# A change to a kernel

A Trainium2 kernel in Tile for eight cores. Each change is traced through the code before it is run; then its result is given, and at the end why.

## The inputs

From the reference program:

~~~python
kernel_name = 'mk_conv_preact_d2_conv_nchw512_ab1c07'
_drawn_inputs = setup_float32
def setup_float32(seed: int = 0):
    np.random.seed(seed)
    _w = jnp.asarray
    def _rec_inputs():
        import jax
        import jax.numpy as jnp
        _gk = jax.random.key(0)
        x = -0.0002928 + 1 * jax.random.normal(jax.random.fold_in(_gk, 1), (8, 512, 32, 32), jnp.float32)
        return x
    x = _rec_inputs()
    def _L0_conv_setup():
        import jax, jax.numpy as jnp
        import numpy as np
        DIM = 512
        NUM_HEADS = 8
        KEY_DIM = 64
        VALUE_DIM = 64
        key = jax.random.key(0)
        k1, k2, k3, k4, k5 = jax.random.split(key, 5)
        s = DIM ** (-0.5)
        x = jax.random.normal(k1, (8, DIM, 32, 32), dtype=jnp.float32)
        query_proj = jax.random.normal(k2, (NUM_HEADS, KEY_DIM, DIM), dtype=jnp.float32) * s
        key_proj = jax.random.normal(k3, (DIM, KEY_DIM), dtype=jnp.float32) * s
        value_proj = jax.random.normal(k4, (DIM, VALUE_DIM), dtype=jnp.float32) * s
        out_proj = jax.random.normal(k5, (DIM, NUM_HEADS, VALUE_DIM), dtype=jnp.float32) * s
        return {'x': x, 'query_proj': query_proj, 'key_proj': key_proj, 'value_proj': value_proj, 'out_proj': out_proj}
    _L0_conv_all = _L0_conv_setup()
    _L0_conv_in = {k: v for k, v in _L0_conv_all.items() if k in ('query_proj', 'key_proj', 'value_proj', 'out_proj', )}
    del _L0_conv_all
    def _L1_conv_setup():
        import jax, jax.numpy as jnp
        import numpy as np
        key = jax.random.key(0)
        k1, k2, k3, k4, k5 = jax.random.split(key, 5)
        B, Cin, H, W = (64, 512, 28, 28)
        Cout, Rout, Rin, KH, KW = (512, 128, 128, 3, 3)
        scale = 0.05
        return {'x': jax.random.normal(k1, (B, Cin, H, W), dtype=jnp.float32), 'first_factor': jax.random.normal(k2, (Rin, Cin), dtype=jnp.float32) * scale, 'core_tensor': jax.random.normal(k3, (Rout, Rin, KH, KW), dtype=jnp.float32) * scale, 'last_factor': jax.random.normal(k4, (Cout, Rout), dtype=jnp.float32) * scale, 'bias': jax.random.normal(k5, (Cout,), dtype=jnp.float32) * scale}
    _L1_conv_all = _L1_conv_setup()
    _L1_conv_in = {k: v for k, v in _L1_conv_all.items() if k in ('first_factor', 'core_tensor', 'last_factor', 'bias', )}
    del _L1_conv_all
    return {
        "x": x,
        "L0_conv_query_proj": _L0_conv_in["query_proj"],
        "L0_conv_key_proj": _L0_conv_in["key_proj"],
        "L0_conv_value_proj": _L0_conv_in["value_proj"],
        "L0_conv_out_proj": _L0_conv_in["out_proj"],
        "L1_conv_first_factor": _L1_conv_in["first_factor"],
        "L1_conv_core_tensor": _L1_conv_in["core_tensor"],
        "L1_conv_last_factor": _L1_conv_in["last_factor"],
        "L1_conv_bias": _L1_conv_in["bias"],
    }
def setup_float32(seed=0):
    import zlib
    import numpy as np
    out = dict(_drawn_inputs(seed))
    spreads = {}
    factors = {}
    for name, (base, spread) in spreads.items():
        noise = np.random.default_rng([zlib.crc32(name.encode()), seed]).standard_normal(out[name].shape)
        drawn = base * np.exp(spread * noise) if base else spread * noise
        out[name] = jnp.asarray(drawn.astype(out[name].dtype))
    for name, factor in factors.items():
        out[name] = (out[name] * factor).astype(out[name].dtype)
    return out
def setup_inputs():
    return {k: jnp.asarray(v).astype(jnp.bfloat16) for k, v in setup_float32(0).items()}
~~~

## The kernel

This version passes the check below.

~~~python
import numpy as np
from contextlib import ExitStack
import ml_dtypes
import concourse.bass as bass
import concourse.tile as tile
from concourse import mybir
from concourse.libnrt import (
    PhysicalAddress,
    get_dma_mask_from_physical,
    logical_to_physical_core_id,
)
F32 = mybir.dt.float32
BF16 = mybir.dt.bfloat16
ACT = mybir.ActivationFunctionType
ALU = mybir.AluOpType
def input_shard_spec():
    return {"x": (("core_a", "core_b", "hbm"), None, None, None)}
def kernel(tc: tile.TileContext, ins: dict, outs: list) -> None:
    nc = tc.nc
    out = outs[0]
    x = ins["x"][0].rearrange("(t p) h w -> p t (h w)", p=128)
    wq = ins["L0_conv_query_proj"].rearrange("h k d -> (h k) d").rearrange("(c p) d -> p c d", p=128)
    wk = ins["L0_conv_key_proj"].rearrange("(t p) k -> p t k", p=128)
    wv = ins["L0_conv_value_proj"].rearrange("(t p) k -> p t k", p=128)
    wo = ins["L0_conv_out_proj"].rearrange("d h v -> d (h v)").rearrange("(t p) e -> p t e", p=128)
    ff = ins["L1_conv_first_factor"]
    core = ins["L1_conv_core_tensor"].rearrange("p q a b -> p q (a b)")
    lf = ins["L1_conv_last_factor"].rearrange("(t p) r -> p t r", p=128)
    bias = ins["L1_conv_bias"].rearrange("(t p) -> p t", p=128)
    ident_np = np.eye(128, dtype=np.float32).astype(ml_dtypes.bfloat16)
    group_np = np.kron(np.eye(8), np.full((16, 16), 1.0 / 16)).astype(np.float32)
    ident_d = nc.inline_tensor(ident_np, name="ident_c")
    group_d = nc.inline_tensor(group_np, name="group_c")
    with (
        tc.tile_pool(name="const", bufs=1) as cp,
        tc.tile_pool(name="pp", bufs=3) as pp,
        tc.tile_pool(name="small", bufs=4) as sp,
        tc.tile_pool(name="psM", bufs=2, space=bass.MemoryType.PSUM) as psM,
        ExitStack() as tail_pools,
    ):
        loop_pools = ExitStack()
        psS = loop_pools.enter_context(tc.tile_pool(name="psS", bufs=2, space=bass.MemoryType.PSUM))
        psO = loop_pools.enter_context(tc.tile_pool(name="psO", bufs=1, space=bass.MemoryType.PSUM))
        fixed = tc.manual_schedule(
            engines={mybir.EngineType.PE, mybir.EngineType.Activation, mybir.EngineType.DVE}
        )
        fixed.__enter__()
        res = cp.tile([128, 8, 2, 2, 2, 512], BF16, name="res")
        collective = tc.collective(replica_groups=[list(range(8))], shared_outs=[res[:]], sems=8)
        cc_ = collective.__enter__()
        x_sb = cp.tile([128, 4, 1024], BF16, name="x_sb")
        for t in (0, 2):
            nc.sync.dma_start(out=x_sb[:, t, :], in_=x[:, t, :])
            nc.scalar.dma_start(out=x_sb[:, t + 1, :], in_=x[:, t + 1, :])
        nc.scalar.preload_act_table_set("natural_log_exp_and_others")
        group = cp.tile([128, 128], F32, name="group")
        nc.sync.dma_start(out=group[:], in_=group_d[:, :])
        ident = cp.tile([128, 128], BF16, name="ident")
        nc.sync.dma_start(out=ident[:], in_=ident_d[:, :])
        wq_n = cp.tile([128, 4, 512], BF16, name="wq_n")
        for cols in (slice(0, 256), slice(256, 512)):
            nc.sync.dma_start(out=wq_n[:, :, cols], in_=wq[:, :, cols])
        wkk = cp.tile([128, 4, 128], BF16, name="wkk")
        nc.sync.dma_start(out=wkk[:, :, 0:64], in_=wk)
        wv_n = cp.tile([128, 4, 64], BF16, name="wv_n")
        nc.sync.dma_start(out=wv_n[:], in_=wv)
        wo_n = cp.tile([128, 4, 512], BF16, name="wo_n")
        nc.sync.dma_start(out=wo_n[:], in_=wo)
        ff_n = cp.tile([128, 512], BF16, name="ff_n")
        nc.sync.dma_start(out=ff_n[:], in_=ff[:, :])
        lf_n = cp.tile([128, 4, 128], BF16, name="lf_n")
        nc.sync.dma_start(out=lf_n[:], in_=lf)
        core_n = cp.tile([128, 128, 9], BF16, name="core_n")
        nc.sync.dma_start(out=core_n[:], in_=core)
        bias_b = cp.tile([128, 4], BF16, name="bias_b")
        with nc.allow_non_contiguous_dma(reason="512 bias words"):
            nc.sync.dma_start(out=bias_b[:], in_=bias)
        warm = cp.tile([128, 512], BF16, name="warm")
        nc.vector.memset(warm[:], 0.0)
        pw = psM.tile([128, 512], F32, name="pw", tag="m")
        def keep_warm(k):
            for _ in range(k):
                nc.tensor.matmul(pw[:], lhsT=warm[:, 0:128], rhs=warm[:], start=True, stop=True)
        eps = cp.tile([128, 1], F32, name="eps")
        nc.vector.memset(eps[:], 1e-5)
        v_sb = cp.tile([128, 8, 65], BF16, name="v_sb")
        nc.gpsimd.memset(v_sb[:, :, 64:65], 1.0)
        half_group = cp.tile([128, 128], F32, name="half_group")
        nc.gpsimd.tensor_scalar(out=half_group[:], in0=group[:], scalar1=0.5, scalar2=None, op0=ALU.mult)
        rpad = cp.tile([128, 34, 34], BF16, name="rpad")
        nc.gpsimd.memset(rpad[:], 0.0)
        nc.gpsimd.tensor_copy(out=wkk[:, :, 64:128], in_=wkk[:, :, 0:64])
        bias_sb = cp.tile([128, 4], F32, name="bias_sb")
        nc.gpsimd.tensor_copy(out=bias_sb[:], in_=bias_b[:])
        def stats_dve(st, pieces, name):
            bn = sp.tile([128, len(pieces), 6], F32, name="bn_" + name)
            for j, piece in enumerate(pieces):
                nc.vector.bn_stats(out=bn[:, j, :], in_=piece)
            nc.vector.bn_aggr(out=st, in_=bn[:])
            nc.vector.scalar_tensor_tensor(
                out=st[:, 1:2], in0=st[:, 0:1], scalar=st[:, 0:1], in1=st[:, 1:2], op0=ALU.mult, op1=ALU.add
            )
        def stats_act(st, src, copy, name):
            junk = pp.tile([128, 1024], BF16, name="junk", bufs=2)
            n = src.shape[-1]
            nc.scalar.activation(
                out=junk[:, 0:n], in_=src, func=ACT.Square, scale=1.0 / 32.0, accum_out=st[:, 1:2]
            )
            if copy is None:
                junk = pp.tile([128, 1024], BF16, name="junk", bufs=2)
                nc.scalar.activation(
                    out=junk[:, 0:n], in_=src, func=ACT.Copy, scale=1.0 / 1024.0, accum_out=st[:, 0:1]
                )
            else:
                nc.scalar.activation(out=copy, in_=src, func=ACT.Copy, accum_out=st[:, 0:1])
        def variance(ps, k, name):
            var = sp.tile([128, k], F32, name="var_" + name)
            for i in range(k):
                nc.vector.tensor_scalar(
                    out=var[:, i:i + 1], in0=ps[:, i, 0:1], scalar1=ps[:, i, 0:1], scalar2=ps[:, i, 1:2],
                    op0=ALU.mult, op1=ALU.subtract,
                )
            mean = sp.tile([128, k], F32, name="mean_" + name)
            nc.vector.tensor_copy(out=mean[:], in_=ps[:, :, 0])
            return mean, var
        def inverse_deviation(var, k, name):
            scale = sp.tile([128, k], F32, name="scale_" + name)
            nc.scalar.activation(out=scale[:], in_=var[:], func=ACT.Ln, scale=-1.0, bias=eps[:])
            nc.scalar.activation(out=scale[:], in_=scale[:], func=ACT.Exp, scale=-0.5)
            return scale
        def normalise(out, src, mean, scale):
            nc.vector.tensor_scalar(out=out, in0=src, scalar1=mean, scalar2=scale, op0=ALU.subtract, op1=ALU.mult)
        stats1 = cp.tile([128, 4, 2], F32, name="stats1")
        stats1b = cp.tile([128, 2], F32, name="stats1b")
        stats_act(stats1[:, 1, :], x_sb[:, 1, :], None, "a")
        stats_act(stats1b, x_sb[:, 3, 512:1024], None, "a")
        stats_dve(stats1[:, 0, :], [x_sb[:, 0, 0:512], x_sb[:, 0, 512:1024]], "a")
        stats_dve(stats1[:, 2, :], [x_sb[:, 2, 0:512], x_sb[:, 2, 512:1024]], "a")
        stats_dve(stats1[:, 3, :], [x_sb[:, 3, 0:512]], "a3")
        wqT = cp.tile([128, 4, 512], BF16, name="wqT")
        woT = cp.tile([128, 4, 512], BF16, name="woT")
        ffT = cp.tile([128, 4, 128], BF16, name="ffT")
        lfT = cp.tile([128, 4, 128], BF16, name="lfT")
        coreT = cp.tile([128, 9, 128], BF16, name="coreT")
        keep_warm(17)
        pq16 = psS.tile([128, 4, 512], BF16, name="ps")
        def transpose_wq(t):
            for c in range(4):
                nc.tensor.transpose(pq16[:, t, c * 128:(c + 1) * 128], wq_n[:, c, t * 128:(t + 1) * 128], ident[:])
        for t in range(2):
            transpose_wq(t)
        ps1 = psM.tile([128, 4, 2], F32, name="ps1", tag="m")
        nc.tensor.matmul(ps1[:, 0:3, :], lhsT=group[:], rhs=stats1[:, 0:3, :], start=True, stop=True)
        nc.tensor.matmul(ps1[:, 3, :], lhsT=group[:], rhs=stats1b[:], start=True, stop=False)
        nc.tensor.matmul(ps1[:, 3, :], lhsT=half_group[:], rhs=stats1[:, 3, :], start=False, stop=True)
        for t in range(2):
            nc.scalar.copy(out=wqT[:, t, :], in_=pq16[:, t, :])
        mean1, var1 = variance(ps1, 4, "a")
        scale1 = inverse_deviation(var1, 4, "a")
        for t in range(2, 4):
            transpose_wq(t)
        nc.scalar.copy(out=wqT[:, 2:4, :], in_=pq16[:, 2:4, :])
        keep_warm(3)
        xn = cp.tile([128, 4, 1024], BF16, name="xn")
        for t in range(4):
            normalise(xn[:, t, 0:512], x_sb[:, t, 0:512], mean1[:, t:t + 1], scale1[:, t:t + 1])
        ones = cp.tile([128, 1], F32, name="ones")
        nc.gpsimd.memset(ones[:], 1.0)
        good = cp.tile([128, 2, 4], F32, name="good")
        nc.gpsimd.memset(good[:], 0.0)
        kk = cp.tile([128, 1024], BF16, name="kk")
        q_sb = cp.tile([128, 4, 1024], BF16, name="q_sb")
        shift = cp.tile([128, 1], F32, name="shift")
        mean_x = sp.tile([128, 4], F32, name="mean_x")
        nc.gpsimd.tensor_copy(out=mean_x[:, 0:3], in_=stats1[:, 0:3, 0])
        nc.gpsimd.tensor_scalar(
            out=mean_x[:, 3:4], in0=stats1[:, 3, 0:1], scalar1=0.5, scalar2=stats1b[:, 0:1], op0=ALU.mult, op1=ALU.add
        )
        nc.gpsimd.tensor_tensor(out=mean_x[:], in0=mean_x[:], in1=mean1[:], op=ALU.subtract)
        mean_xn = sp.tile([128, 4], BF16, name="mean_xn")
        nc.gpsimd.tensor_tensor(out=mean_xn[:], in0=mean_x[:], in1=scale1[:], op=ALU.mult)
        early = psS.tile([128, 2, 512], F32, name="ps")
        def project_key_mean():
            for t in range(4):
                nc.tensor.matmul(
                    early[:, 0, 0:1], lhsT=wkk[:, t, :], rhs=mean_xn[:, t:t + 1], start=t == 0, stop=t == 3
                )
            nc.scalar.activation(out=shift[:], in_=early[:, 0, 0:1], func=ACT.Copy, scale=-1.0)
        def project_k(j):
            pk = psM.tile([128, 512], F32, name="pk", tag="m")
            for t in range(4):
                nc.tensor.matmul(pk[:], lhsT=wkk[:, t, :], rhs=xn[:, t, j * 512:(j + 1) * 512], start=t == 0, stop=t == 3)
                if t < 3:
                    yield
            if j == 0:
                nc.scalar.activation(out=kk[:, 0:256], in_=pk[:, 0:256], func=ACT.Identity, bias=shift[:])
            first = 256 if j == 0 else 0
            nc.vector.tensor_scalar(
                out=kk[:, j * 512 + first:(j + 1) * 512], in0=pk[:, first:512], scalar1=shift[:], scalar2=None,
                op0=ALU.add,
            )
        def project_q_pair(g, u):
            pq = psM.tile([128, 2, 256], F32, name="pq", tag="m")
            cols = slice(u * 256, (u + 1) * 256)
            for i in range(2):
                for t in range(4):
                    c = 2 * g + i
                    nc.tensor.matmul(
                        pq[:, i, :], lhsT=wqT[:, t, c * 128:(c + 1) * 128], rhs=xn[:, t, cols],
                        start=t == 0, stop=t == 3,
                    )
                    if t % 2 == 1 and (i, t) != (1, 3):
                        yield
            nc.vector.tensor_copy(out=q_sb[:, 2 * g:2 * g + 2, cols], in_=pq[:])
        def project_first_q():
            for c in range(2):
                pq = psM.tile([128, 256], F32, name="pq0", tag="m") if c == 0 else early[:, 1, 0:256]
                for t in range(4):
                    nc.tensor.matmul(
                        pq[:], lhsT=wqT[:, t, c * 128:(c + 1) * 128], rhs=xn[:, t, 0:256], start=t == 0, stop=t == 3
                    )
                if c == 0:
                    nc.scalar.copy(out=q_sb[:, c, 0:256], in_=pq[:])
                else:
                    nc.vector.tensor_copy(out=q_sb[:, c, 0:256], in_=pq[:])
        def project_q(c, j):
            pq = psM.tile([128, 512], F32, name="pqj", tag="m")
            for t in range(4):
                nc.tensor.matmul(
                    pq[:], lhsT=wqT[:, t, c * 128:(c + 1) * 128], rhs=xn[:, t, j * 512:(j + 1) * 512],
                    start=t == 0, stop=t == 3,
                )
                if t < 3:
                    yield
            nc.vector.tensor_copy(out=q_sb[:, c, j * 512:(j + 1) * 512], in_=pq[:])
        def project_v(half):
            pv = psM.tile([128, 4, 64], F32, name="pv", tag="m")
            for i in range(4):
                m = half * 4 + i
                for t in range(4):
                    nc.tensor.matmul(
                        pv[:, i, :], lhsT=xn[:, t, m * 128:(m + 1) * 128], rhs=wv_n[:, t, :],
                        start=t == 0, stop=t == 3,
                    )
                if i == 1:
                    yield
            nc.vector.tensor_copy(out=v_sb[:, half * 4:half * 4 + 4, 0:64], in_=pv[:])
        def run(gen):
            for _ in gen:
                pass
        def factor_weights(turned, part):
            pt = psM.tile([128, 4, 128], BF16, name="ptw", tag="m")
            for t in range(4):
                nc.tensor.transpose(pt[:, t, :], part(t), ident[:])
            nc.vector.tensor_copy(out=turned[:], in_=pt[:])
            return
            yield
        def conv_weights(part):
            first = part * 3
            pt = psM.tile([128, 3, 128], BF16, name="ptc", tag="m")
            for i in range(3):
                nc.tensor.transpose(pt[:, i, :], core_n[:, :, first + i], ident[:])
            nc.vector.tensor_copy(out=coreT[:, first:first + 3, :], in_=pt[:])
            return
            yield
        x1 = cp.tile([128, 4, 1024], BF16, name="x1")
        xn2 = cp.tile([128, 4, 1024], BF16, name="xn2")
        stats2 = cp.tile([128, 4, 2], F32, name="stats2")
        steps = [(u, g, m) for u in range(4) for g in range(2) for m in range(8)]
        scores = {}
        now = 0
        def emit_scores(s):
            u, g, m = s
            ps = psS.tile([128, 2, 512], F32, name="ps")
            for cc in range(2):
                for e in range(2):
                    nc.tensor.matmul(
                        ps[:, e, cc * 256:(cc + 1) * 256],
                        lhsT=kk[e * 64:(e + 1) * 64, m * 128:(m + 1) * 128],
                        rhs=q_sb[e * 64:(e + 1) * 64, 2 * g + cc, u * 256:(u + 1) * 256], start=True, stop=True,
                    )
            scores[s] = ps
        def transpose_o(o_sb, oT, g):
            pt = psM.tile([128, 512], BF16, name="pto", tag="m")
            for cc in range(2):
                for i in range(2):
                    nc.tensor.transpose(
                        pt[:, (cc * 2 + i) * 128:(cc * 2 + i + 1) * 128],
                        o_sb[:, cc * 2 + i, :, :].rearrange("p e v -> p (e v)"), ident[:]
                    )
            nc.vector.tensor_copy(out=oT[:, 2 * g:2 * g + 2, :].rearrange("p c n -> p (c n)"), in_=pt[:])
            return
            yield
        def project_out(oT, u, par):
            px = psM.tile([128, 512], F32, name="px", tag="m")
            for c in range(4):
                nc.tensor.matmul(px[:], lhsT=oT[:, c, par::2], rhs=woT[:, c, :], start=c == 0, stop=c == 3)
                if c < 3:
                    yield
            cols = slice(par * 512, (par + 1) * 512)
            nc.vector.tensor_tensor(out=x1[:, u, cols], in0=px[:], in1=x_sb[:, u, cols], op=ALU.add)
            if par == 1:
                stats_dve(stats2[:, u, :], [x1[:, u, 0:512], x1[:, u, 512:1024]], "b")
                if u < 2:
                    add_extra(norm2(u), now + 2, now + 6)
        def norm2(u):
            ps = psM.tile([128, 1, 2], F32, name="ps2", tag="m")
            nc.tensor.matmul(ps[:, 0, :], lhsT=group[:], rhs=stats2[:, u, :], start=True, stop=True)
            mean2, var2 = variance(ps, 1, "b")
            def rest():
                scale2 = inverse_deviation(var2, 1, "b")
                normalise(xn2[:, u, :], x1[:, u, :], mean2[:, 0:1], scale2[:, 0:1])
            side.setdefault(now + 2, []).append(rest)
            return
            yield
        queue = []
        side = {}
        ended = [-1, -1]
        def add_extra(gen, ready, soft, hard=10000):
            queue.append([False, ready, soft, hard, gen])
        def run_extras(n, budget):
            while queue:
                due = any(item[3] <= n for item in queue)
                if budget <= 0 and not due:
                    return
                items = [item for item in queue if item[0]]
                if not items:
                    items = [item for item in queue if item[1] <= n]
                    if not due and ended[-2] >= n:
                        return
                if not items:
                    return
                item = min(items, key=lambda it: (it[3] > n, it[2]))
                item[0] = True
                budget -= 1
                if next(item[4], "end") == "end":
                    queue.remove(item)
                    ended.append(n)
        project_key_mean()
        run(project_k(0))
        project_first_q()
        for t in range(4):
            normalise(xn[:, t, 512:1024], x_sb[:, t, 512:1024], mean1[:, t:t + 1], scale1[:, t:t + 1])
        def evacuate_wo(c):
            nc.vector.tensor_copy(out=woT[:, c, :], in_=po16[:, c, :])
        po16 = psO.tile([128, 4, 512], BF16, name="po")
        for c in range(4):
            for t in range(4):
                nc.tensor.transpose(po16[:, c, t * 128:(t + 1) * 128], wo_n[:, t, c * 128:(c + 1) * 128], ident[:])
        for c in range(4):
            side.setdefault(1 + c, []).append(lambda c=c: evacuate_wo(c))
        emit_scores(steps[0])
        emit_scores(steps[1])
        run(project_k(1))
        add_extra(project_q_pair(1, 0), 0, 3, 4)
        add_extra(project_v(0), 0, 5, 5)
        add_extra(project_v(1), 0, 6, 6)
        add_extra(project_q_pair(0, 1), 0, 10, 12)
        add_extra(project_q_pair(1, 1), 0, 16, 20)
        for c in range(4):
            add_extra(project_q(c, 1), 0, (23, 25, 27, 29)[c], 28 if c < 2 else 36)
        for part in range(3):
            add_extra(conv_weights(part), 0, (44, 48, 52)[part])
        add_extra(factor_weights(ffT, lambda t: ff_n[:, t * 128:(t + 1) * 128]), 0, 40)
        add_extra(factor_weights(lfT, lambda t: lf_n[:, t, :]), 0, 42)
        outputs = {}
        def divide(po, o_sb, first, count):
            po4 = po[:, :, 0:260].rearrange("p e (i v) -> p e i v", v=65)
            nc.vector.tensor_tensor(
                out=o_sb[:, first:first + count].rearrange("p i e v -> p e i v"),
                in0=po4[:, :, first:first + count, 0:64],
                in1=rec_of[id(po)][:, :, first:first + count].unsqueeze(3).to_broadcast([128, 2, count, 64]),
                op=ALU.mult,
            )
        rec_of = {}
        quad_out = []
        def reciprocals(po):
            po4 = po[:, :, 0:260].rearrange("p e (i v) -> p e i v", v=65)
            rec = sp.tile([128, 2, 4], F32, name="rec")
            nc.vector.reciprocal(out=rec[:], in_=po4[:, :, :, 64])
            rec_of[id(po)] = rec
            nc.vector.scalar_tensor_tensor(
                out=good[:], in0=po4[:, :, :, 64], scalar=1e30, in1=good[:], op0=ALU.is_le, op1=ALU.add
            )
        def finish_quad(u, g, n):
            po = outputs.pop((u, g))
            reciprocals(po)
            o_sb = pp.tile([128, 4, 2, 64], BF16, name="o_sb", bufs=2)
            divide(po, o_sb, 0, 4)
            if g == 0:
                outputs[u] = pp.tile([128, 4, 256], BF16, name="oT", bufs=2)
            oT = outputs[u]
            if u == 3:
                quad_out.append(o_sb)
                return
            add_extra(transpose_o(o_sb, oT, g), n + 2, n + 8)
            if g == 1:
                add_extra(project_out(oT, u, 0), n + 3, n + (24 if u < 2 else 6))
                add_extra(project_out(oT, u, 1), n + 3, n + (25 if u < 2 else 7))
        def accumulate(step, half, p, first, last):
            u, g, m = step
            if first:
                outputs[u, g] = psO.tile([128, 2, 512], F32, name="po")
            po = outputs[u, g]
            for i in range(4):
                for r in range(2):
                    e = half ^ r
                    rows = slice(r * 64, (r + 1) * 64)
                    nc.tensor.matmul(
                        po[:, e, i * 65:(i + 1) * 65], lhsT=p[rows, e, i * 128:(i + 1) * 128], rhs=v_sb[rows, m, :],
                        start=first and i == 0, stop=last and i == 3, skip_group_check=True,
                    )
        def accumulate_whole(step, p):
            u, g, m = step
            if m == 0:
                outputs[u, g] = psO.tile([128, 2, 512], F32, name="po")
            po = outputs[u, g]
            for e in range(2):
                for i in range(4):
                    nc.tensor.matmul(
                        po[:, e, i * 65:(i + 1) * 65], lhsT=p[:, e, i * 128:(i + 1) * 128], rhs=v_sb[:, m, :],
                        start=m == 0 and i == 0, stop=m == 7 and i == 3, skip_group_check=True,
                    )
        halved = 7
        plan = {}
        for quad in range(8):
            base = 8 * quad
            own = steps[base:base + 8]
            if quad < halved:
                first = quad % 2
                order = [(base + 7, first, range(0, 4)), (base + 8, first, range(4, 8)),
                         (base + 11, 1 - first, range(0, 4)), (base + 12, 1 - first, range(4, 8))]
                for phase, half, ms in order:
                    plan.setdefault(phase, []).extend((own[m], half) for m in ms)
            else:
                for m in range(8):
                    plan.setdefault(base + max(m, 5), []).append((own[m], None))
        probs = {}
        for n in range(len(steps)):
            now = n
            s = steps[n]
            p = pp.tile([128, 2, 512], BF16, name="p", bufs=14)
            nc.scalar.activation(out=p[:], in_=scores.pop(s)[:], func=ACT.Exp)
            probs[s] = p
            for fn in side.pop(n, ()):
                fn()
            if n + 2 < len(steps):
                emit_scores(steps[n + 2])
            for step, half in plan.get(n, ()):
                u, g, m = step
                if half is None:
                    accumulate_whole(step, probs.pop(step))
                    finished = m == 7
                else:
                    second = half != (2 * u + g) % 2
                    accumulate(step, half, probs[step], m == 0 and not second, m == 7 and second)
                    if second:
                        probs.pop(step)
                    finished = m == 7 and second
                if finished and n < len(steps) - 1:
                    finish_quad(u, g, n)
            if n == 61:
                run_extras(1000, 1000)
                assert not queue
            elif n < 7 or n % 8 in (1, 2, 5, 6):
                run_extras(n, 2)
            elif n in (59, 60):
                run_extras(n, 1)
            if n == 62:
                oT = outputs[3]
                pt = psS.tile([128, 2, 1024], BF16, name="ps")
                for i in range(4):
                    nc.tensor.transpose(
                        pt[:, 0, i * 128:(i + 1) * 128], quad_out[0][:, i].rearrange("p e v -> p (e v)"), ident[:]
                    )
                nc.vector.tensor_copy(out=oT[:, 0:2, :].rearrange("p c n -> p (c n)"), in_=pt[:, 0, 0:512])
            if n == 62:
                px3 = [psM.tile([128, 512], F32, name="px3", tag="m") for _ in range(2)]
                for par in range(2):
                    nc.tensor.matmul(
                        px3[par][:], lhsT=ident[:], rhs=x_sb[:, 3, par * 512:(par + 1) * 512], start=True, stop=False
                    )
        assert not queue and not probs and not side
        po = outputs.pop((3, 1))
        oT = outputs.pop(3)
        reciprocals(po)
        o_sb = pp.tile([128, 4, 2, 64], BF16, name="o_sb", bufs=2)
        divide(po, o_sb, 0, 2)
        divide(po, o_sb, 2, 2)
        loop_pools.close()
        psT = tail_pools.enter_context(tc.tile_pool(name="psT", bufs=4, space=bass.MemoryType.PSUM))
        def bank(dtype=F32):
            return psT.tile([128, 2048 // mybir.dt.size(dtype)], dtype, name="bank")
        def r_part(pr, j, t):
            nc.tensor.matmul(
                pr[j][:], lhsT=ffT[:, t, :], rhs=xn2[:, t, j * 512:(j + 1) * 512], start=t == 0, stop=t >= 2,
                skip_group_check=t == 3,
            )
        def out_part(par, c):
            nc.tensor.matmul(px3[par][:], lhsT=oT[:, c, par::2], rhs=woT[:, c, :], start=False, stop=c == 3)
        def group_mean(pairs, name):
            ps = bank()
            for i, (weights, st) in enumerate(pairs):
                nc.tensor.matmul(ps[:, 0:2], lhsT=weights[:], rhs=st, start=i == 0, stop=i == len(pairs) - 1)
            return variance(ps[:, 0:2].unsqueeze(1), 1, name)
        for c in range(2):
            out_part(0, c)
        turned = []
        for cc in range(2):
            turned.append(bank(BF16))
            for i in range(2):
                nc.tensor.transpose(
                    turned[cc][:, i * 128:(i + 1) * 128],
                    o_sb[:, cc * 2 + i, :, :].rearrange("p e v -> p (e v)"), ident[:]
                )
        for c in range(2):
            out_part(1, c)
        nc.scalar.copy(out=oT[:, 2, :], in_=turned[0][:, 0:256])
        nc.vector.tensor_copy(out=oT[:, 3, :], in_=turned[1][:, 0:256])
        mean_2, var_2 = group_mean([(group, stats2[:, 2, :])], "u")
        scale_2 = inverse_deviation(var_2, 1, "u")
        ps_good = bank()
        nc.tensor.matmul(ps_good[0:1, 0:8], lhsT=ones[:], rhs=good[:].rearrange("p e i -> p (e i)"), start=True, stop=True)
        rows_good = sp.tile([1, 1], F32, name="rows_good")
        nc.vector.tensor_reduce(out=rows_good[:], in_=ps_good[0:1, 0:8], axis=mybir.AxisListType.X, op=ALU.add)
        unsafe = cp.tile([1, 1], mybir.dt.int32, name="unsafe")
        nc.vector.tensor_scalar(out=unsafe[:], in0=rows_good[:], scalar1=8192.0, scalar2=None, op0=ALU.is_lt)
        for par in range(2):
            for c in (2, 3):
                out_part(par, c)
        tail_a = sp.tile([128, 2], F32, name="tail_a")
        tail_b = sp.tile([128, 2], F32, name="tail_b")
        stats_act(tail_a, px3[0][:], None, "t")
        normalise(xn2[:, 2, :], x1[:, 2, :], mean_2[:, 0:1], scale_2[:, 0:1])
        stats_dve(tail_b, [px3[1][:]], "t")
        nc.scalar.copy(out=x1[:, 3, 0:512], in_=px3[0][:])
        pr = [psT.tile([128, 512], F32, name="pr", bufs=2) for _ in range(2)]
        for j in range(2):
            for t in range(2):
                r_part(pr, j, t)
        mean2, var2 = group_mean([(group, tail_a[:]), (half_group, tail_b[:])], "t")
        for j in range(2):
            r_part(pr, j, 2)
        dummy = bank()
        for _ in range(3):
            nc.tensor.matmul(dummy[:], lhsT=warm[:, 0:128], rhs=warm[:], start=True, stop=True)
        nc.vector.tensor_copy(out=x1[:, 3, 512:1024], in_=px3[1][:])
        scale2 = inverse_deviation(var2, 1, "t")
        for j in range(2):
            cols = slice(j * 512, (j + 1) * 512)
            normalise(xn2[:, 3, cols], x1[:, 3, cols], mean2[:, 0:1], scale2[:, 0:1])
        y_sb = cp.tile([128, 1024], BF16, name="y_sb")
        mine = [[cp.tile([128, 2, 512], BF16, name=f"mine{j}{h}") for h in range(2)] for j in range(2)]
        def residual(j):
            pz = []
            for d in range(4):
                pz.append(bank())
                nc.tensor.matmul(
                    pz[d][:], lhsT=ident[:], rhs=x1[:, d, j * 512:(j + 1) * 512], start=True, stop=False
                )
            return pz
        def convolve(j):
            py = psM.tile([128, 512], F32, name="py", tag="m")
            for a in range(9):
                dy, dx = a // 3, a % 3
                nc.tensor.matmul(
                    py[:], lhsT=coreT[:, a, :], rhs=rpad[:, 16 * j + dy:16 * j + dy + 16, dx:dx + 32],
                    start=a == 0, stop=a == 8,
                )
            nc.scalar.copy(out=y_sb[:, j * 512:(j + 1) * 512], in_=py[:])
        def last_factor(j, pz):
            cols = slice(j * 512, (j + 1) * 512)
            for d in range(4):
                nc.tensor.matmul(pz[d][:], lhsT=lfT[:, d, :], rhs=y_sb[:, cols], start=False, stop=True)
                dst = mine[j][d // 2][:, d % 2, :]
                if d % 2 == 0:
                    nc.vector.tensor_scalar(
                        out=dst, in0=pz[d][:], scalar1=bias_sb[:, d:d + 1], scalar2=None, op0=ALU.add
                    )
                else:
                    nc.scalar.activation(out=dst, in_=pz[d][:], func=ACT.Identity, bias=bias_sb[:, d:d + 1])
        def factored_convolution(pr):
            for j in range(2):
                r_part(pr, j, 3)
            nc.vector.tensor_copy(out=rpad[:, 1:17, 1:33], in_=pr[0][:].rearrange("p (a b) -> p a b", b=32))
            nc.scalar.copy(out=rpad[:, 17:33, 1:33], in_=pr[1][:].rearrange("p (a b) -> p a b", b=32))
            pz = residual(0)
            convolve(0)
            last_factor(0, pz)
            convolve(1)
            pz = residual(1)
            last_factor(1, pz)
        redo = nc.values_load(unsafe[0:1, 0:1], min_val=0, max_val=1)
        fixed.__exit__(None, None, None)
        with tc.If(redo != 0, preferred_fallthrough_block=False):
            with tc.For_i(0, 4096, 128) as at:
                q_rows = pp.tile([128, 128], BF16, name="q_rows", bufs=1)
                nc.vector.tensor_copy(out=q_rows[:], in_=q_sb[:].rearrange("p c n -> p (c n)")[:, bass.ds(at, 128)])
                o_rows = pp.tile([128, 2, 64], BF16, name="o_rows", bufs=1)
                for e in range(2):
                    rows = slice(e * 64, e * 64 + 64)
                    halves = [bank(), bank()]
                    top = sp.tile([128, 3], F32, name="top")
                    for j in range(2):
                        nc.tensor.matmul(
                            halves[j][:], lhsT=q_rows[rows, :], rhs=kk[rows, j * 512:(j + 1) * 512],
                            start=True, stop=True,
                        )
                        nc.vector.tensor_reduce(
                            out=top[:, j:j + 1], in_=halves[j][:], axis=mybir.AxisListType.X, op=ALU.max
                        )
                    nc.vector.tensor_scalar(
                        out=top[:, 2:3], in0=top[:, 0:1], scalar1=top[:, 1:2], scalar2=-1.0, op0=ALU.max, op1=ALU.mult
                    )
                    p_row = pp.tile([128, 1024], BF16, name="p_row", bufs=1)
                    for j in range(2):
                        nc.scalar.activation(
                            out=p_row[:, j * 512:(j + 1) * 512], in_=halves[j][:], func=ACT.Exp, bias=top[:, 2:3]
                        )
                    turned_p = bank(BF16)
                    for m in range(8):
                        nc.tensor.transpose(
                            turned_p[:, m * 128:(m + 1) * 128], p_row[:, m * 128:(m + 1) * 128], ident[:]
                        )
                    p_col = pp.tile([128, 1024], BF16, name="p_col", bufs=1)
                    nc.vector.tensor_copy(out=p_col[:], in_=turned_p[:])
                    po_row = bank()
                    for m in range(8):
                        nc.tensor.matmul(
                            po_row[:, 0:65], lhsT=p_col[:, m * 128:(m + 1) * 128], rhs=v_sb[:, m, :],
                            start=m == 0, stop=m == 7,
                        )
                    rec_row = sp.tile([128, 1], F32, name="rec_row")
                    nc.vector.reciprocal(out=rec_row[:], in_=po_row[:, 64:65])
                    nc.vector.tensor_scalar(
                        out=o_rows[:, e, :], in0=po_row[:, 0:64], scalar1=rec_row[:, 0:1], scalar2=None, op0=ALU.mult
                    )
                turned_o = bank(BF16)
                nc.tensor.transpose(turned_o[:, 0:128], o_rows[:].rearrange("p e v -> p (e v)"), ident[:])
                nc.vector.tensor_copy(
                    out=xn[:].rearrange("p c n -> p (c n)")[:, bass.ds(at, 128)], in_=turned_o[:, 0:128]
                )
            for u in range(4):
                for par in range(2):
                    px = bank()
                    for c in range(4):
                        nc.tensor.matmul(
                            px[:], lhsT=xn[:, c, u * 256 + par:(u + 1) * 256:2], rhs=woT[:, c, :],
                            start=c == 0, stop=c == 3,
                        )
                    cols = slice(par * 512, (par + 1) * 512)
                    nc.vector.tensor_tensor(out=x1[:, u, cols], in0=px[:], in1=x_sb[:, u, cols], op=ALU.add)
                stats_dve(stats2[:, u, :], [x1[:, u, 0:512], x1[:, u, 512:1024]], "b")
                mean_f, var_f = group_mean([(group, stats2[:, u, :])], "f")
                scale_f = inverse_deviation(var_f, 1, "f")
                normalise(xn2[:, u, :], x1[:, u, :], mean_f[:, 0:1], scale_f[:, 0:1])
            for t in range(3):
                r_part(pr, 0, t)
                r_part(pr, 1, t)
        fixed = tc.manual_schedule(
            engines={mybir.EngineType.PE, mybir.EngineType.Activation, mybir.EngineType.DVE}
        )
        fixed.__enter__()
        factored_convolution(pr)
        fixed.__exit__(None, None, None)
        groups = {"own": (1,), "across": (4, 5), "beside": (2, 3), "corner": (6, 7)}
        sems = {}
        for g, ranks in groups.items():
            for j in range(2):
                sems[g, j] = cc_.sems[len(sems)]
        group_of = {r: g for g, ranks in groups.items() for r in ranks}
        for j, h in ((0, 0), (0, 1), (1, 0), (1, 1)):
            for arm in tc.SwitchCoreId([mybir.EngineType.Pool, mybir.EngineType.SP], n=256):
                rank = arm.logical % 8
                base = arm.logical - rank
                phys0 = logical_to_physical_core_id(base, arm.node_id_4)
                if rank:
                    pa = PhysicalAddress.from_phys(phys0)
                    cc_.remote_dma(
                        res[:, rank, j, h], mine[j][h][:], remote_sem=sems[group_of[rank], j], pid=pa.pnc,
                        routing_id=pa.rid, dma_engine_mask=get_dma_mask_from_physical(arm.pa.phys, phys0),
                    )
                    continue
                def store(engine, r, j, first, count, src):
                    engine.dma_start(
                        out=out[r, first * 128:(first + count) * 128, 16 * j:16 * j + 16].rearrange(
                            "(d p) h w -> p d (h w)", p=128
                        ),
                        in_=src,
                    )
                def receive(engine, g, j):
                    ranks = groups[g]
                    count = sum(
                        get_dma_mask_from_physical(
                            logical_to_physical_core_id(base + r, arm.node_id_4), phys0
                        ).bit_count()
                        for r in ranks
                    )
                    cc_.wait_inc(sems[g, j], 2 * count, acquire=[res[:, ranks[0]:ranks[-1] + 1, j]])
                    for r in ranks:
                        store(engine, r, j, 0, 4, res[:, r, j].rearrange("p h d n -> p (h d) n"))
                if (j, h) == (0, 0):
                    cc_.wait_entry_barrier(synchronizes=[res[:]])
                store(nc.sync, 0, j, 2 * h, 2, mine[j][h][:])
                if (j, h) == (0, 1):
                    receive(nc.sync, "own", 0)
                if (j, h) == (1, 1):
                    receive(nc.sync, "across", 0)
                    receive(nc.gpsimd, "beside", 0)
                    receive(nc.sync, "own", 1)
                    receive(nc.gpsimd, "corner", 0)
                    receive(nc.sync, "across", 1)
                    receive(nc.gpsimd, "beside", 1)
                    receive(nc.gpsimd, "corner", 1)
        collective.__exit__(None, None, None)
~~~

## The check

Each version is built for the chip and then run in the instruction-level simulator with its race detector on. The run must end, and the outputs must be finite and agree with the reference within bounds. A version can fail by a data race, a semaphore race, a deadlock, NaN or inf, wrong values, a read of memory that it has not written, or a refusal by the build. The simulator fills memory that was never written with NaN and refuses most reads of bytes that still belong to an earlier tile. Tile gives a tile its slot at its first write; tiles of one tag take their slots in the order in which the code first writes them, while other ready work may be reordered; a deadlock over slots is found when the kernel is built.

## Change 1, to the kernel above

~~~diff
--- before.py
+++ after.py
@@ -114,14 +114,18 @@
             else:
                 nc.scalar.activation(out=copy, in_=src, func=ACT.Copy, accum_out=st[:, 0:1])
         def variance(ps, k, name):
+            mean = sp.tile([128, k], F32, name="mean_" + name)
             var = sp.tile([128, k], F32, name="var_" + name)
-            for i in range(k):
+            if k == 1:
                 nc.vector.tensor_scalar(
-                    out=var[:, i:i + 1], in0=ps[:, i, 0:1], scalar1=ps[:, i, 0:1], scalar2=ps[:, i, 1:2],
+                    out=var[:], in0=ps[:, 0, 0:1], scalar1=ps[:, 0, 0:1], scalar2=ps[:, 0, 1:2],
                     op0=ALU.mult, op1=ALU.subtract,
                 )
-            mean = sp.tile([128, k], F32, name="mean_" + name)
-            nc.vector.tensor_copy(out=mean[:], in_=ps[:, :, 0])
+                nc.vector.tensor_copy(out=mean[:], in_=ps[:, :, 0])
+            else:
+                nc.vector.tensor_copy(out=mean[:], in_=ps[:, :, 0])
+                nc.vector.tensor_tensor(out=var[:], in0=mean[:], in1=mean[:], op=ALU.mult)
+                nc.vector.tensor_tensor(out=var[:], in0=var[:], in1=ps[:, :, 1], op=ALU.subtract)
             return mean, var
         def inverse_deviation(var, k, name):
             scale = sp.tile([128, k], F32, name="scale_" + name)
@@ -139,8 +143,8 @@
         stats_dve(stats1[:, 3, :], [x_sb[:, 3, 0:512]], "a3")
         wqT = cp.tile([128, 4, 512], BF16, name="wqT")
         woT = cp.tile([128, 4, 512], BF16, name="woT")
-        ffT = cp.tile([128, 4, 128], BF16, name="ffT")
-        lfT = cp.tile([128, 4, 128], BF16, name="lfT")
+        ffT = cp.tile([128, 512], BF16, name="ffT")
+        lfT = cp.tile([128, 512], BF16, name="lfT")
         coreT = cp.tile([128, 9, 128], BF16, name="coreT")
         keep_warm(17)
         pq16 = psS.tile([128, 4, 512], BF16, name="ps")
@@ -162,8 +166,11 @@
         nc.scalar.copy(out=wqT[:, 2:4, :], in_=pq16[:, 2:4, :])
         keep_warm(3)
         xn = cp.tile([128, 4, 1024], BF16, name="xn")
-        for t in range(4):
-            normalise(xn[:, t, 0:512], x_sb[:, t, 0:512], mean1[:, t:t + 1], scale1[:, t:t + 1])
+        def normalise_x(cols):
+            for t in range(4):
+                normalise(xn[:, t, cols], x_sb[:, t, cols], mean1[:, t:t + 1], scale1[:, t:t + 1])
+        normalise_x(slice(0, 256))
+        normalise_x(slice(256, 512))
         ones = cp.tile([128, 1], F32, name="ones")
         nc.gpsimd.memset(ones[:], 1.0)
         good = cp.tile([128, 2, 4], F32, name="good")
@@ -186,19 +193,18 @@
                     early[:, 0, 0:1], lhsT=wkk[:, t, :], rhs=mean_xn[:, t:t + 1], start=t == 0, stop=t == 3
                 )
             nc.scalar.activation(out=shift[:], in_=early[:, 0, 0:1], func=ACT.Copy, scale=-1.0)
-        def project_k(j):
-            pk = psM.tile([128, 512], F32, name="pk", tag="m")
+        def project_k(first, end):
+            pk = psM.tile([128, end - first], F32, name="pk", tag="m")
             for t in range(4):
-                nc.tensor.matmul(pk[:], lhsT=wkk[:, t, :], rhs=xn[:, t, j * 512:(j + 1) * 512], start=t == 0, stop=t == 3)
+                nc.tensor.matmul(pk[:], lhsT=wkk[:, t, :], rhs=xn[:, t, first:end], start=t == 0, stop=t == 3)
                 if t < 3:
                     yield
-            if j == 0:
-                nc.scalar.activation(out=kk[:, 0:256], in_=pk[:, 0:256], func=ACT.Identity, bias=shift[:])
-            first = 256 if j == 0 else 0
-            nc.vector.tensor_scalar(
-                out=kk[:, j * 512 + first:(j + 1) * 512], in0=pk[:, first:512], scalar1=shift[:], scalar2=None,
-                op0=ALU.add,
-            )
+            if first == 0:
+                nc.scalar.activation(out=kk[:, first:end], in_=pk[:], func=ACT.Identity, bias=shift[:])
+            else:
+                nc.vector.tensor_scalar(
+                    out=kk[:, first:end], in0=pk[:], scalar1=shift[:], scalar2=None, op0=ALU.add
+                )
         def project_q_pair(g, u):
             pq = psM.tile([128, 2, 256], F32, name="pq", tag="m")
             cols = slice(u * 256, (u + 1) * 256)
@@ -248,11 +254,11 @@
         def run(gen):
             for _ in gen:
                 pass
-        def factor_weights(turned, part):
-            pt = psM.tile([128, 4, 128], BF16, name="ptw", tag="m")
-            for t in range(4):
-                nc.tensor.transpose(pt[:, t, :], part(t), ident[:])
-            nc.vector.tensor_copy(out=turned[:], in_=pt[:])
+        def turn_weights(turned, parts):
+            pt = psM.tile([128, 512], BF16, name="ptw", tag="m")
+            for t, part in enumerate(parts):
+                nc.tensor.transpose(pt[:, t * 128:(t + 1) * 128], part, ident[:])
+            nc.vector.tensor_copy(out=turned, in_=pt[:])
             return
             yield
         def conv_weights(part):
@@ -318,40 +324,34 @@
         ended = [-1, -1]
         def add_extra(gen, ready, soft, hard=10000):
             queue.append([False, ready, soft, hard, gen])
-        def run_extras(n, budget):
+        def run_extras(n, room):
+            used = 0.0
             while queue:
                 due = any(item[3] <= n for item in queue)
-                if budget <= 0 and not due:
-                    return
+                if used + piece > room and not due:
+                    return used
                 items = [item for item in queue if item[0]]
                 if not items:
                     items = [item for item in queue if item[1] <= n]
                     if not due and ended[-2] >= n:
-                        return
+                        return used
                 if not items:
-                    return
+                    return used
                 item = min(items, key=lambda it: (it[3] > n, it[2]))
                 item[0] = True
-                budget -= 1
+                used += piece
                 if next(item[4], "end") == "end":
                     queue.remove(item)
                     ended.append(n)
+            return used
         project_key_mean()
-        run(project_k(0))
+        run(project_k(0, 256))
         project_first_q()
-        for t in range(4):
-            normalise(xn[:, t, 512:1024], x_sb[:, t, 512:1024], mean1[:, t:t + 1], scale1[:, t:t + 1])
-        def evacuate_wo(c):
-            nc.vector.tensor_copy(out=woT[:, c, :], in_=po16[:, c, :])
-        po16 = psO.tile([128, 4, 512], BF16, name="po")
-        for c in range(4):
-            for t in range(4):
-                nc.tensor.transpose(po16[:, c, t * 128:(t + 1) * 128], wo_n[:, t, c * 128:(c + 1) * 128], ident[:])
-        for c in range(4):
-            side.setdefault(1 + c, []).append(lambda c=c: evacuate_wo(c))
+        run(project_k(256, 512))
+        normalise_x(slice(512, 1024))
         emit_scores(steps[0])
         emit_scores(steps[1])
-        run(project_k(1))
+        run(project_k(512, 1024))
         add_extra(project_q_pair(1, 0), 0, 3, 4)
         add_extra(project_v(0), 0, 5, 5)
         add_extra(project_v(1), 0, 6, 6)
@@ -361,8 +361,11 @@
             add_extra(project_q(c, 1), 0, (23, 25, 27, 29)[c], 28 if c < 2 else 36)
         for part in range(3):
             add_extra(conv_weights(part), 0, (44, 48, 52)[part])
-        add_extra(factor_weights(ffT, lambda t: ff_n[:, t * 128:(t + 1) * 128]), 0, 40)
-        add_extra(factor_weights(lfT, lambda t: lf_n[:, t, :]), 0, 42)
+        for c in range(4):
+            columns = slice(c * 128, (c + 1) * 128)
+            add_extra(turn_weights(woT[:, c, :], [wo_n[:, t, columns] for t in range(4)]), 0, 13 + c)
+        add_extra(turn_weights(ffT[:], [ff_n[:, t * 128:(t + 1) * 128] for t in range(4)]), 0, 40)
+        add_extra(turn_weights(lfT[:], [lf_n[:, t, :] for t in range(4)]), 0, 42)
         outputs = {}
         def divide(po, o_sb, first, count):
             po4 = po[:, :, 0:260].rearrange("p e (i v) -> p e i v", v=65)
@@ -385,15 +388,15 @@
         def finish_quad(u, g, n):
             po = outputs.pop((u, g))
             reciprocals(po)
-            o_sb = pp.tile([128, 4, 2, 64], BF16, name="o_sb", bufs=2)
+            o_sb = pp.tile([128, 4, 2, 64], BF16, name="o_sb", bufs=4)
             divide(po, o_sb, 0, 4)
             if g == 0:
-                outputs[u] = pp.tile([128, 4, 256], BF16, name="oT", bufs=2)
+                outputs[u] = pp.tile([128, 4, 256], BF16, name="oT", bufs=3)
             oT = outputs[u]
             if u == 3:
                 quad_out.append(o_sb)
                 return
-            add_extra(transpose_o(o_sb, oT, g), n + 2, n + 8)
+            add_extra(transpose_o(o_sb, oT, g), n + 2, n + 5, n + 14)
             if g == 1:
                 add_extra(project_out(oT, u, 0), n + 3, n + (24 if u < 2 else 6))
                 add_extra(project_out(oT, u, 1), n + 3, n + (25 if u < 2 else 7))
@@ -435,6 +438,9 @@
             else:
                 for m in range(8):
                     plan.setdefault(base + max(m, 5), []).append((own[m], None))
+        exp_time, score_time, switch_time, half_time, latency, piece = 0.904, 0.26, 0.105, 0.133, 0.2, 0.265
+        pe = 2 * score_time + 1.2
+        exp_end = [score_time + latency + exp_time, score_time + latency + 2 * exp_time]
         probs = {}
         for n in range(len(steps)):
             now = n
@@ -446,6 +452,8 @@
                 fn()
             if n + 2 < len(steps):
                 emit_scores(steps[n + 2])
+                pe = max(pe, exp_end[n] + latency / 2) + score_time
+                exp_end.append(max(exp_end[n + 1], pe + latency) + exp_time)
             for step, half in plan.get(n, ()):
                 u, g, m = step
                 if half is None:
@@ -459,13 +467,16 @@
                     finished = m == 7 and second
                 if finished and n < len(steps) - 1:
                     finish_quad(u, g, n)
+            pe += half_time / 2 * sum(1 if half is not None else 2 for _, half in plan.get(n, ()))
             if n == 61:
-                run_extras(1000, 1000)
+                run_extras(20000, 0.0)
                 assert not queue
-            elif n < 7 or n % 8 in (1, 2, 5, 6):
-                run_extras(n, 2)
-            elif n in (59, 60):
-                run_extras(n, 1)
+            elif n < 59:
+                room = exp_end[n + 2] - score_time - latency - 2 * switch_time - pe
+                used = run_extras(n, room if n < 7 or room > 3 * piece else 0.0)
+                pe += used + 2 * switch_time * (used > 0)
+            elif n < 61:
+                run_extras(n, piece)
             if n == 62:
                 oT = outputs[3]
                 pt = psS.tile([128, 2, 1024], BF16, name="ps")
@@ -484,7 +495,7 @@
         po = outputs.pop((3, 1))
         oT = outputs.pop(3)
         reciprocals(po)
-        o_sb = pp.tile([128, 4, 2, 64], BF16, name="o_sb", bufs=2)
+        o_sb = pp.tile([128, 4, 2, 64], BF16, name="o_sb", bufs=4)
         divide(po, o_sb, 0, 2)
         divide(po, o_sb, 2, 2)
         loop_pools.close()
@@ -493,7 +504,7 @@
             return psT.tile([128, 2048 // mybir.dt.size(dtype)], dtype, name="bank")
         def r_part(pr, j, t):
             nc.tensor.matmul(
-                pr[j][:], lhsT=ffT[:, t, :], rhs=xn2[:, t, j * 512:(j + 1) * 512], start=t == 0, stop=t >= 2,
+                pr[j][:], lhsT=ffT[:, t * 128:(t + 1) * 128], rhs=xn2[:, t, j * 512:(j + 1) * 512], start=t == 0, stop=t >= 2,
                 skip_group_check=t == 3,
             )
         def out_part(par, c):
@@ -571,7 +582,7 @@
         def last_factor(j, pz):
             cols = slice(j * 512, (j + 1) * 512)
             for d in range(4):
-                nc.tensor.matmul(pz[d][:], lhsT=lfT[:, d, :], rhs=y_sb[:, cols], start=False, stop=True)
+                nc.tensor.matmul(pz[d][:], lhsT=lfT[:, d * 128:(d + 1) * 128], rhs=y_sb[:, cols], start=False, stop=True)
                 dst = mine[j][d // 2][:, d % 2, :]
                 if d % 2 == 0:
                     nc.vector.tensor_scalar(
~~~

### Trace

1. Hunks in order.
 - `variance`: `mean_*` and `var_*` (pool `small`); for k = 4 one copy and two `tensor_tensor`; k = 1 keeps its old form.
 - `ffT`, `lfT`: shape `[128, 512]` instead of `[128, 4, 128]`.
 - `normalise_x(cols)`: `xn` columns 0:256, 256:512, later 512:1024.
 - `project_k(first, end)`: PSUM tag `m`, `kk`, ScalarE for first = 0, otherwise VectorE.
 - `turn_weights` replaces `factor_weights`; tag `m`, 2-D bf16 tile.
 - `run_extras(n, room)`: a time budget, returns `used`.
 - Prologue: `po16` and `evacuate_wo` removed, `project_k` split in three.
 - Four `woT` extras added, soft 13..16; `ffT`/`lfT` extras reworded.
 - `o_sb` bufs 2 to 4, `oT` bufs 2 to 3, `transpose_o` soft n+5 and hard n+14.
 - Timing constants, `pe`, `exp_end`, `room`; the flush at n = 61.
 - `r_part`, `last_factor`: slices of the 2-D weights.

2. `variance`, k = 4. Is the sign kept? The old result was `mean*mean - E2`; the new one squares `mean` into `var`, then subtracts `ps[:, :, 1]`. That is the negative variance again, and `Ln` has `scale=-1.0, bias=eps`. Shapes are all [128,4]. Operands: the first `tensor_tensor` has two SBUF inputs starting at partition 0, the second has one SBUF and one PSUM input. The Trainium skill's PSUM page allows VectorE at most one PSUM tensor input, which holds here. The in-place `var` is element for element. The three VectorE operations chain read-after-write; the tiles are pool tiles, so their dependencies are tracked and semaphores are generated. `mean` is written before `var` reads it.

3. Prologue `xn` and `kk`. Who writes each range before it is read?
 - `project_k(0, 256)` and `project_first_q` read `xn` 0:256, written by the first `normalise_x`.
 - `project_k(256, 512)` reads what the second wrote.
 - `project_k(512, 1024)` comes after `normalise_x(slice(512, 1024))`.
 - `emit_scores(steps[0])` and `steps[1]` need `kk` 0:256 and `q_sb` c = 0, 1, columns 0:256; all were emitted earlier.
 - `steps[2]`, emitted at n = 0, needs `kk` 256:384, also earlier.
 - `shift` is written in `project_key_mean` before both kinds of `kk` evacuation.

4. Do the slots of that prologue form a cycle under fixed engine order? Tag `m`, two slots, in first-write order: `pw`, `ps1`, pk(0:256), `pq0`, pk(256:512), pk(512:1024). pk(0:256) takes a slot after the last `keep_warm(3)` or after `variance` has read `ps1`; `normalise_x` needs only `mean1`/`scale1`. pk(256:512) follows the ScalarE read of pk(0:256); the last one follows the ScalarE copy of `pq0`. In `psS`, `pq16` is released by the `wqT` copies, and `early` by `shift` and the VectorE copy of c = 1; all precede the exps on their queues. VectorE's order is normalise 0:512, the q copy, `kk` 256:512, normalise 512:1024; none waits on a PE instruction placed after one that waits for it. No cycle appears.

5. `project_k` width: pk is `[128, 256]`, 1 KiB, inside one bank; the ScalarE bias and VectorE scalar are [128,1]. Both engines write fp32-computed values to SBUF.

6. `run_extras` names. `piece` is assigned in `kernel` after the function is defined; is it bound at the first call? The first call is at n = 0, after `exp_time, ..., piece = ...`. Every exit returns `used`, so `used > 0` compares a number. `exp_end` starts with two entries and gets index n+2 at trip n, before `exp_end[n + 2]` is read; the last such read is n = 58, index 60. In bounds.

7. Could small `room` leave a producer unemitted before its consumer? The due test bypasses room: `if used + piece > room and not due`. `run_extras` is called on every n through 61.
 - `project_q_pair(1, 0)`, hard 4; `steps[8]` is emitted at n = 6.
 - `project_v(0)`, hard 5, and `project_v(1)`, hard 6; first accumulations at n = 7 (m 0..3) and n = 8 (m 4..7).
 - `project_q_pair(0, 1)`, hard 12; `steps[16]` at n = 14. `(1, 1)`, hard 20; `steps[24]` at n = 22.
 - `project_q(0..1, 1)`, hard 28; `steps[32]` at n = 30. c = 2, 3, hard 36; `steps[40]` at n = 38.
 A started generator is finished first, but the loop continues while anything is due, so each deadline is met within its trip.

8. `woT` has no hard deadline. Can `project_out` be emitted before the turns? `project_out` for u = 0 is added at n = 20 with soft 44, 45 and hard 10000. The choice is `(it[3] > n, it[2])`; `woT` turns have ready 0 and soft 13..16, so among items not due they always go before `project_out`. At the flush all are due and soft still decides. Every `project_out` therefore follows the four turns. The same key puts `transpose_o` (n+5) before `project_out` (n+6 at the least), including u = 2: soft 57 against 58. The tail reads `woT`, `ffT`, `lfT` and `coreT` after `assert not queue`.

9. The flush: `run_extras(20000, 0.0)`. Hard 10000 is at most 20000, so everything is due and zero room does not matter. A late `project_out(oT, 1, 1)` adds `norm2` with ready 63, which passes `item[1] <= n`; its `rest` goes to `side[63]`, popped at n = 63, so both asserts hold. At n = 59, 60 the test `0.265 > 0.265` is false once, giving one piece.

10. Tags under delay. `o_sb`: quads are divided at 12, 20, 28, 36, 44, 52, 60, then the tail. The fifth reuses the first's slot at 44, and its transposes are emitted by n = 26. `oT`: three slots, u = 3 first written at n = 62, after the flush has emitted every read of u = 0. `po` is now alone in `psO`: the first accumulation of a quad is at base+7, the previous quad's divide at base+4; for quad 7, 61 against 60. Only one generator is in progress at once, so `px` holds one `m` slot and no other extra takes the second out of turn. `px3` takes both at n = 62 with the queue empty.

11. `turn_weights`: `pt[:, t*128:(t+1)*128]` is the transpose of `wo_n[:, t, columns]`, as `po16[:, c, ...]` was. The bf16 output is unit step, even runs, one 1 KiB region. The flattened `ffT[:, t*128:...]` matches the old `ffT[:, t, :]`; `lfT` likewise, and no 3-D use remains.

12. Space: `o_sb` grows by 2 × 1024 B and `oT` by 2048 B. The large tiles come to about 194 KiB (64 in `res`, 28 in `p`), with a few KiB of small ones, against about 208 KiB; the padding of small tiles is not shown exactly, and the margin looks like several KiB.

13. Weighing. No fault was found. The riskiest new access is the read of `woT` by `project_out` without a hard deadline; `min(items, key=lambda it: (it[3] > n, it[2]))` with soft 13..16 closes it. Remaining doubt lies in the space total and slot timing. The forecast is a pass.

Verdict before the run: it passes the check (chance of passing: 90 in 100).

### Result

The version passed the check.

## Why change 1 passed

A near version deadlocked:

~~~text
concourse.bass_interp.DeadlockException: Deadlock detected!
Tile o_sb_996 (needed by I-997, InstTensorTensor from kernel.py::372) is waiting for a slot of tag 'o_sb' (without tag= or offset=, a tile's tag is its name) of pool 'pp' (bufs=2); all of that tag's slots are held by o_sb_590, o_sb_784.
If the tiles on a line above must be live at the same time, raise bufs= for their tag or give some of them another tag.
Core 0, ins I-1004, InstTensorCopy from kernel.py::241 deadlocked waiting for instruction I-997, InstTensorTensor from kernel.py::372 to start in instruction I-1004
[cut]
~~~

From that version to this one:

~~~diff
--- before.py
+++ after.py
@@ -389,13 +389,13 @@
             po = outputs.pop((u, g))
             reciprocals(po)
-            o_sb = pp.tile([128, 4, 2, 64], BF16, name="o_sb", bufs=2)
+            o_sb = pp.tile([128, 4, 2, 64], BF16, name="o_sb", bufs=4)
             divide(po, o_sb, 0, 4)
             if g == 0:
-                outputs[u] = pp.tile([128, 4, 256], BF16, name="oT", bufs=2)
+                outputs[u] = pp.tile([128, 4, 256], BF16, name="oT", bufs=3)
             oT = outputs[u]
             if u == 3:
                 quad_out.append(o_sb)
                 return
-            add_extra(transpose_o(o_sb, oT, g), n + 2, n + 8)
+            add_extra(transpose_o(o_sb, oT, g), n + 2, n + 5, n + 14)
             if g == 1:
                 add_extra(project_out(oT, u, 0), n + 3, n + (24 if u < 2 else 6))
@@ -496,5 +496,5 @@
         oT = outputs.pop(3)
         reciprocals(po)
-        o_sb = pp.tile([128, 4, 2, 64], BF16, name="o_sb", bufs=2)
+        o_sb = pp.tile([128, 4, 2, 64], BF16, name="o_sb", bufs=4)
         divide(po, o_sb, 0, 2)
         divide(po, o_sb, 2, 2)
~~~

The easiest place to break was the `o_sb` slot. In trip n, `finish_quad` emits the `divide` that writes a new `o_sb` before `run_extras` emits any transpose of an older one. Engine order is fixed by `tc.manual_schedule`, so a reader of the older tile emitted before that `divide` is safe, and, where the `divide` needs the older tile's slot, one emitted later is safe only if it needs nothing that stands behind the `divide`.

Quads are divided at n = 12, 20, 28, 36, 44, 52, 60, then in the tail. `add_extra(transpose_o(o_sb, oT, g), n + 2, n + 5, n + 14)` makes the first tile's transposes due at 26, whatever `room` says. With `bufs=4` its slot is wanted again only at 44.

The near version has `n + 8` as a soft rank only, hard 10000, and two slots. Its message shows `o_sb_996`, needed by I-997 at the `divide`, blocked while `o_sb_590` and `o_sb_784` hold both slots, and I-1004 waiting for I-997. Likely these are the third and the first two quads. The link from I-1004 back to the transposes is cut; likely PE work ahead of them needs the PSUM slot that I-1004 frees. The rule, under a fixed engine order as here: when all of a tag's slots are held, the last use of at least one of the tiles that hold them must be issued without needing anything behind the next writer. Deadline alone, or slots alone: not run.

On a chip. No chip run of this version is shown, and a pass in the simulator leaves that open.

The trace in hindsight. The forecast was right. Step 10 decided it: "The fifth reuses the first's slot at 44, and its transposes are emitted by n = 26". Recounted, 12 + 14 = 26, and the divides fall every 8 trips up to 60, so both numbers hold. Step 7 supplies the mechanism, a due item that bypasses `room`.

By the code, step 5 is wrong for one of its three calls: `project_k(512, 1024)` makes `pk` `[128, 512]`, 2 KiB, which still fits one bank.

Step 13 ranked the `woT` read as riskiest; the near run points to `o_sb` instead, which step 10 had closed. The pass settles the doubts of steps 12 and 13 on space and slot timing for this build. Recounted, the large tiles of step 12 do come to about 194 KiB; small-tile padding stayed an estimate there.

To carry over. When a change paces deferred work by a time budget under a fixed engine order, compute for each rotating tag the trip of the next first write and the latest trip at which the old tile's last reader is forced out; a soft rank gives no such bound.
